# Attention phase: start-up schedule of the third block's normalisation, turn and copy, with a new PSUM place for the clock-keeping matmuls

A Trainium2 kernel in raw Bass, reviewed for correctness before it was run.

## The reference

~~~python
import numpy as np
import jax
import jax.numpy as jnp
def _softmax(x, axis=-1):
    return jax.nn.softmax(x, axis=axis)
def _gelu(x):
    return jax.nn.gelu(x, approximate=True)
def _silu(x):
    return jax.nn.silu(x)
def _sigmoid(x):
    return jax.nn.sigmoid(x)
def _layernorm(x, axis=-1, eps=1e-05):
    m = jnp.mean(x, axis=axis, keepdims=True)
    v = jnp.var(x, axis=axis, keepdims=True)
    return (x - m) / jnp.sqrt(v + eps)
def _scatter_add(tgt, idx, src, axis=0):
    return tgt.at[idx].add(src)
def _segment_sum(src, seg, n):
    return jax.ops.segment_sum(src, seg, n)
kernel_name = 'mk_seq_preln_d2_jaxref_r8_32ae03'
def setup_inputs(seed: int=0):
    np.random.seed(seed)
    _w = jnp.asarray
    def _L0_attn_setup():
        import jax, jax.numpy as jnp
        import numpy as np
        B, T, FEATS, HEAD = (2, 256, 256, 16)
        DIM_HEAD = FEATS // HEAD
        EPS = float(jnp.finfo(jnp.float32).eps)
        def _rms_norm(u, g):
            return u * jax.lax.rsqrt(jnp.mean(u * u, axis=-1, keepdims=True) + EPS) * g
        key = jax.random.key(seed)
        kx, kw = jax.random.split(key)
        x = jax.random.normal(kx, (B, T, FEATS), dtype=jnp.float32)
        W = jax.random.normal(kw, (FEATS, FEATS), dtype=jnp.float32) / np.sqrt(FEATS)
        g1 = jnp.ones((DIM_HEAD,), dtype=jnp.float32)
        g2 = jnp.ones((DIM_HEAD,), dtype=jnp.float32)
        g3 = jnp.ones((DIM_HEAD,), dtype=jnp.float32)
        return {'x': x, 'W': W, 'g1': g1, 'g2': g2, 'g3': g3}
    _L0_attn_in = _L0_attn_setup()
    def _L0_ffn_setup():
        import jax, jax.numpy as jnp
        import numpy as np
        B, S, D = (2, 512, 256)
        H = 512
        HS = H // 2
        E = 4
        TOPK = 2
        SCALE = 0.02
        def _swiglu(xt, wu, wg, wd):
            return jax.nn.silu(xt @ wu.T) * (xt @ wg.T) @ wd.T
        key = jax.random.key(seed)
        ks = jax.random.split(key, 8)
        return {'x': jax.random.normal(ks[0], (B, S, D), dtype=jnp.float32), 'gate_w': jax.random.normal(ks[1], (E, D), dtype=jnp.float32) * SCALE, 'w1': jax.random.normal(ks[2], (E, H, D), dtype=jnp.float32) * SCALE, 'w3': jax.random.normal(ks[3], (E, H, D), dtype=jnp.float32) * SCALE, 'w2': jax.random.normal(ks[4], (E, D, H), dtype=jnp.float32) * SCALE, 'sw1': jax.random.normal(ks[5], (HS, D), dtype=jnp.float32) * SCALE, 'sw3': jax.random.normal(ks[6], (HS, D), dtype=jnp.float32) * SCALE, 'sw2': jax.random.normal(ks[7], (D, HS), dtype=jnp.float32) * SCALE}
    _L0_ffn_in = _L0_ffn_setup()
    def _L1_attn_setup():
        import jax, jax.numpy as jnp
        import numpy as np
        B, T, D = (4, 512, 256)
        LAYER_ID, N_LAYERS = (0, 12)
        LN_EPS = 1e-05
        def _wkv(w, u, k, v):
            Bb, Tt, Dd = k.shape
            neg_ew = -jnp.exp(w)
            def step(carry, kv):
                aa, bb, pp = carry
                kt, vt = kv
                qt = jnp.maximum(pp, kt + u)
                e1 = jnp.exp(pp - qt)
                e2 = jnp.exp(kt + u - qt)
                out = (e1 * aa + e2 * vt) / (e1 * bb + e2)
                pp_new = jnp.maximum(pp + neg_ew, kt)
                f1 = jnp.exp(pp - pp_new)
                f2 = jnp.exp(kt - pp_new)
                return ((f1 * aa + f2 * vt, f1 * bb + f2, pp_new), out)
            init = (jnp.zeros((Bb, Dd), k.dtype), jnp.zeros((Bb, Dd), k.dtype), jnp.full((Bb, Dd), -1e+38, k.dtype))
            kT = jnp.swapaxes(k, 0, 1)
            vT = jnp.swapaxes(v, 0, 1)
            _, outT = jax.lax.scan(step, init, (kT, vT))
            return jnp.swapaxes(outT, 0, 1)
        key = jax.random.key(seed)
        ks = jax.random.split(key, 9)
        s = 0.02
        x = jax.random.normal(ks[0], (B, T, D), jnp.float32)
        Wk = jax.random.normal(ks[1], (D, D), jnp.float32) * s
        Wv = jax.random.normal(ks[2], (D, D), jnp.float32) * s
        Wr = jax.random.normal(ks[3], (D, D), jnp.float32) * s
        Wo = jax.random.normal(ks[4], (D, D), jnp.float32) * s
        tm_k = jax.random.uniform(ks[5], (1, 1, D), jnp.float32)
        tm_v = jax.random.uniform(ks[6], (1, 1, D), jnp.float32)
        tm_r = jax.random.uniform(ks[7], (1, 1, D), jnp.float32)
        ratio_0_to_1 = LAYER_ID / max(N_LAYERS - 1, 1)
        ratio_1_to_almost_0 = 1.0 - LAYER_ID / N_LAYERS
        i = jnp.arange(D, dtype=jnp.float32)
        time_decay = -5.0 + 8.0 * (i / (D - 1)) ** (0.7 + 1.3 * ratio_0_to_1)
        zigzag = (jnp.arange(D) % 3 - 1).astype(jnp.float32) * ratio_1_to_almost_0
        time_first = jnp.full((D,), jnp.log(jnp.float32(0.3))) + zigzag
        ln_g = jnp.ones((D,), jnp.float32)
        ln_b = jnp.zeros((D,), jnp.float32)
        return {'x': x, 'Wk': Wk, 'Wv': Wv, 'Wr': Wr, 'Wo': Wo, 'tm_k': tm_k, 'tm_v': tm_v, 'tm_r': tm_r, 'time_decay': time_decay, 'time_first': time_first, 'ln_g': ln_g, 'ln_b': ln_b}
    _L1_attn_in = _L1_attn_setup()
    def _L1_ffn_setup():
        import jax, jax.numpy as jnp
        import numpy as np
        NUM_EXPERTS = 8
        TOP_K = 2
        key = jax.random.key(seed)
        ks = jax.random.split(key, 7)
        B, S, H, I, E = (4, 256, 256, 256, NUM_EXPERTS)
        sc = 0.02
        return {'hidden_states': jax.random.normal(ks[0], (B, S, H), dtype=jnp.float32), 'gate_w': jax.random.normal(ks[1], (E, H), dtype=jnp.float32) * sc, 'gate_b': jax.random.normal(ks[2], (E,), dtype=jnp.float32) * sc, 'w1': jax.random.normal(ks[3], (E, 2 * I, H), dtype=jnp.float32) * sc, 'b1': jax.random.normal(ks[4], (E, 2 * I), dtype=jnp.float32) * sc, 'w2': jax.random.normal(ks[5], (E, H, I), dtype=jnp.float32) * sc, 'b2': jax.random.normal(ks[6], (E, H), dtype=jnp.float32) * sc}
    _L1_ffn_in = _L1_ffn_setup()
    _d = {'L0_attn_x': _L0_attn_in['x'], 'L0_attn_W': _L0_attn_in['W'], 'L0_attn_g1': _L0_attn_in['g1'], 'L0_attn_g2': _L0_attn_in['g2'], 'L0_attn_g3': _L0_attn_in['g3'], 'L0_ffn_gate_w': _L0_ffn_in['gate_w'], 'L0_ffn_w1': _L0_ffn_in['w1'], 'L0_ffn_w3': _L0_ffn_in['w3'], 'L0_ffn_w2': _L0_ffn_in['w2'], 'L0_ffn_sw1': _L0_ffn_in['sw1'], 'L0_ffn_sw3': _L0_ffn_in['sw3'], 'L0_ffn_sw2': _L0_ffn_in['sw2'], 'L1_attn_Wk': _L1_attn_in['Wk'], 'L1_attn_Wv': _L1_attn_in['Wv'], 'L1_attn_Wr': _L1_attn_in['Wr'], 'L1_attn_Wo': _L1_attn_in['Wo'], 'L1_attn_tm_k': _L1_attn_in['tm_k'], 'L1_attn_tm_v': _L1_attn_in['tm_v'], 'L1_attn_tm_r': _L1_attn_in['tm_r'], 'L1_attn_time_decay': _L1_attn_in['time_decay'], 'L1_attn_time_first': _L1_attn_in['time_first'], 'L1_attn_ln_g': _L1_attn_in['ln_g'], 'L1_attn_ln_b': _L1_attn_in['ln_b'], 'L1_ffn_gate_w': _L1_ffn_in['gate_w'], 'L1_ffn_gate_b': _L1_ffn_in['gate_b'], 'L1_ffn_w1': _L1_ffn_in['w1'], 'L1_ffn_b1': _L1_ffn_in['b1'], 'L1_ffn_w2': _L1_ffn_in['w2'], 'L1_ffn_b2': _L1_ffn_in['b2']}
    _x0 = _d['L0_attn_x']
    _d['L0_attn_x'] = jax.random.normal(jax.random.fold_in(jax.random.key(seed), 1), (8, 256, 256), dtype=_x0.dtype)
    del _x0
    return _d
def reference(L0_attn_x, L0_attn_W, L0_attn_g1, L0_attn_g2, L0_attn_g3, L0_ffn_gate_w, L0_ffn_w1, L0_ffn_w3, L0_ffn_w2, L0_ffn_sw1, L0_ffn_sw3, L0_ffn_sw2, L1_attn_Wk, L1_attn_Wv, L1_attn_Wr, L1_attn_Wo, L1_attn_tm_k, L1_attn_tm_v, L1_attn_tm_r, L1_attn_time_decay, L1_attn_time_first, L1_attn_ln_g, L1_attn_ln_b, L1_ffn_gate_w, L1_ffn_gate_b, L1_ffn_w1, L1_ffn_b1, L1_ffn_w2, L1_ffn_b2):
    def _L0_attn_ref(x, W, g1, g2, g3):
        import jax, jax.numpy as jnp
        import numpy as np
        B, T, FEATS, HEAD = (2, 256, 256, 16)
        DIM_HEAD = FEATS // HEAD
        EPS = float(jnp.finfo(jnp.float32).eps)
        def _rms_norm(u, g):
            return u * jax.lax.rsqrt(jnp.mean(u * u, axis=-1, keepdims=True) + EPS) * g
        Bb, Tt, C = x.shape
        sqrt_d = jnp.asarray(DIM_HEAD ** 0.5, dtype=x.dtype)
        w = (x @ W.T).reshape(Bb, Tt, HEAD, DIM_HEAD).transpose(0, 2, 1, 3)
        q = _rms_norm(w, g1)
        k = _rms_norm(w, g2)
        v = _rms_norm(w, g3)
        att = jnp.einsum('bhid,bhjd->bhij', q, k) / sqrt_d
        score = jax.nn.softmax(att, axis=-1) + jax.nn.softmax(att, axis=-2)
        y = jnp.einsum('bhij,bhjd->bihd', score, v).reshape(Bb, Tt, C)
        return y @ W
    def _L0_ffn_ref(x, gate_w, w1, w3, w2, sw1, sw3, sw2):
        import jax, jax.numpy as jnp
        import numpy as np
        B, S, D = (2, 512, 256)
        H = 512
        HS = H // 2
        E = 4
        TOPK = 2
        SCALE = 0.02
        def _swiglu(xt, wu, wg, wd):
            return jax.nn.silu(xt @ wu.T) * (xt @ wg.T) @ wd.T
        orig_shape = x.shape
        xt = x.reshape(-1, orig_shape[-1])
        T = xt.shape[0]
        logits = xt @ gate_w.T
        probs = jax.nn.softmax(logits, axis=-1)
        topk_weight, topk_idx = jax.lax.top_k(probs, TOPK)
        rows = jnp.arange(T)[:, None]
        combine = jnp.zeros((T, E), dtype=x.dtype).at[rows, topk_idx].add(topk_weight)
        y = jnp.zeros_like(xt)
        for e in range(E):
            y = y + combine[:, e:e + 1] * _swiglu(xt, w1[e], w3[e], w2[e])
        y = y + _swiglu(xt, sw1, sw3, sw2)
        return y.reshape(orig_shape)
    def _L1_attn_ref(x, Wk, Wv, Wr, Wo, tm_k, tm_v, tm_r, time_decay, time_first, ln_g, ln_b):
        import jax, jax.numpy as jnp
        import numpy as np
        B, T, D = (4, 512, 256)
        LAYER_ID, N_LAYERS = (0, 12)
        LN_EPS = 1e-05
        def _wkv(w, u, k, v):
            Bb, Tt, Dd = k.shape
            neg_ew = -jnp.exp(w)
            def step(carry, kv):
                aa, bb, pp = carry
                kt, vt = kv
                qt = jnp.maximum(pp, kt + u)
                e1 = jnp.exp(pp - qt)
                e2 = jnp.exp(kt + u - qt)
                out = (e1 * aa + e2 * vt) / (e1 * bb + e2)
                pp_new = jnp.maximum(pp + neg_ew, kt)
                f1 = jnp.exp(pp - pp_new)
                f2 = jnp.exp(kt - pp_new)
                return ((f1 * aa + f2 * vt, f1 * bb + f2, pp_new), out)
            init = (jnp.zeros((Bb, Dd), k.dtype), jnp.zeros((Bb, Dd), k.dtype), jnp.full((Bb, Dd), -1e+38, k.dtype))
            kT = jnp.swapaxes(k, 0, 1)
            vT = jnp.swapaxes(v, 0, 1)
            _, outT = jax.lax.scan(step, init, (kT, vT))
            return jnp.swapaxes(outT, 0, 1)
        xs = jnp.pad(x, ((0, 0), (1, 0), (0, 0)))[:, :-1, :]
        xk = x * tm_k + xs * (1.0 - tm_k)
        xv = x * tm_v + xs * (1.0 - tm_v)
        xr = x * tm_r + xs * (1.0 - tm_r)
        k = jnp.einsum('btd,ed->bte', xk, Wk)
        v = jnp.einsum('btd,ed->bte', xv, Wv)
        r = jax.nn.sigmoid(jnp.einsum('btd,ed->bte', xr, Wr))
        wkv = _wkv(time_decay, time_first, k, v)
        mu = jnp.mean(wkv, axis=-1, keepdims=True)
        var = jnp.mean(jnp.square(wkv - mu), axis=-1, keepdims=True)
        ln = (wkv - mu) * jax.lax.rsqrt(var + LN_EPS) * ln_g + ln_b
        rwkv = r * ln
        return jnp.einsum('btd,ed->bte', rwkv, Wo)
    def _L1_ffn_ref(hidden_states, gate_w, gate_b, w1, b1, w2, b2):
        import jax, jax.numpy as jnp
        import numpy as np
        NUM_EXPERTS = 8
        TOP_K = 2
        B, S, H = hidden_states.shape
        x = hidden_states.reshape(-1, H)
        logits = x @ gate_w.T + gate_b
        top_vals, top_idx = jax.lax.top_k(logits, TOP_K)
        routing = jax.nn.softmax(top_vals.astype(jnp.float32), axis=-1).astype(x.dtype)
        out = jnp.zeros_like(x)
        E = w1.shape[0]
        for e in range(E):
            h = x @ w1[e].T + b1[e]
            x_glu = h[:, 0::2]
            x_lin = h[:, 1::2]
            y = x_glu * jax.nn.sigmoid(1.702 * x_glu) * (x_lin + 1.0)
            ye = y @ w2[e].T + b2[e]
            we = jnp.sum(routing * (top_idx == e), axis=-1)
            out = out + ye * we[:, None]
        return out.reshape(B, S, H)
    x = L0_attn_x
    x = x + _L0_attn_ref(_layernorm(x, axis=-1), L0_attn_W, L0_attn_g1, L0_attn_g2, L0_attn_g3)
    x = x + _L0_ffn_ref(_layernorm(x, axis=-1), L0_ffn_gate_w, L0_ffn_w1, L0_ffn_w3, L0_ffn_w2, L0_ffn_sw1, L0_ffn_sw3, L0_ffn_sw2)
    x = x + _L1_attn_ref(_layernorm(x, axis=-1), L1_attn_Wk, L1_attn_Wv, L1_attn_Wr, L1_attn_Wo, L1_attn_tm_k, L1_attn_tm_v, L1_attn_tm_r, L1_attn_time_decay, L1_attn_time_first, L1_attn_ln_g, L1_attn_ln_b)
    x = x + _L1_ffn_ref(_layernorm(x, axis=-1), L1_ffn_gate_w, L1_ffn_gate_b, L1_ffn_w1, L1_ffn_b1, L1_ffn_w2, L1_ffn_b2)
    return x
_drawn_inputs = setup_inputs
def setup_inputs(seed=0):
    import zlib
    import numpy as np
    out = dict(_drawn_inputs(seed))
    spreads = {'L0_attn_g1': (1.0, 0.2),
     'L0_attn_g2': (1.0, 0.2),
     'L0_attn_g3': (1.0, 0.2),
     'L1_attn_ln_g': (1.0, 0.6),
     'L1_attn_ln_b': (0.0, 0.8)}
    factors = {'L0_ffn_gate_w': 8.0,
     'L0_ffn_w1': 8.0,
     'L0_ffn_w3': 8.0,
     'L0_ffn_w2': 8.0,
     'L0_ffn_sw1': 6.039,
     'L0_ffn_sw3': 5.949,
     'L0_ffn_sw2': 6.0,
     'L1_attn_Wk': 2.711,
     'L1_attn_Wr': 4.589,
     'L1_attn_tm_k': 8.0,
     'L1_attn_tm_v': 5.875,
     'L1_attn_tm_r': 8.0,
     'L1_attn_time_decay': 8.0,
     'L1_attn_time_first': 8.0,
     'L1_ffn_gate_w': 2.669,
     'L1_ffn_gate_b': 8.0,
     'L1_ffn_b1': 8.0,
     'L1_ffn_b2': 7.046}
    for name, (base, spread) in spreads.items():
        noise = np.random.default_rng([zlib.crc32(name.encode()), seed]).standard_normal(out[name].shape)
        drawn = base * np.exp(spread * noise) if base else spread * noise
        out[name] = jnp.asarray(drawn.astype(out[name].dtype))
    for name, factor in factors.items():
        out[name] = (out[name] * factor).astype(out[name].dtype)
    return out
~~~

## The kernel before

This version passed the check below.

Parts that the change does not touch are left out, as marked.

~~~python
from contextlib import ExitStack, contextmanager
import numpy as np
import concourse.bass as bass
from concourse import mybir
ALU = mybir.AluOpType
ACT = mybir.ActivationFunctionType
F32 = mybir.dt.float32
F32R = mybir.dt.float32r
AX_X = mybir.AxisListType.X
P = 128
B, T, D = 8, 256, 256
TOK = B * T
NT = TOK // P
KB = D // P
S = T // P
NH, DH = 16, 16
NP = NH // 2
LN_EPS = 1e-5
RMS_EPS = 1.1920928955078125e-07
def f32(ap):
    return ap.bitcast(F32)
def at_least(eng, semaphore, value):
    if not (isinstance(value, int) and value <= 0):
        eng.wait_ge(semaphore, value)
def upto(value, most):
    return min(value, most) if isinstance(value, int) else value
def split_product(pe, out, lhs, rhs, k_blocks):
    steps = [(a, c, k) for k in range(k_blocks) for a, c in ((0, 0), (0, 1), (1, 0))]
# ... lines 29 to 33 left out
def shared_memory(nc, ctx):
    m = Names()
    sb = lambda name, shape, dt=F32: ctx.enter_context(nc.sbuf_tensor(name, shape, dt))
# ... lines 37 to 51 left out
    m.banks = ctx.enter_context(nc.psum_tensor("banks", [P, 8, 512], F32))
    return m
def attention_phase(nc, m, A, ctx, k, first_inputs):
    SMALL_BOUND = 60.0
    NQ, QH = 4, 4
    NB = QH * S
    SUMS_ON_DVE = NB - S
    I32 = mybir.dt.int32
    sb = lambda name, shape, dt=F32: ctx.enter_context(nc.sbuf_tensor(f"a_{name}", shape, dt))
    sem = lambda name: nc.alloc_semaphore(f"a_{name}")
# ... lines 62 to 77 left out
    ebuf = sb("e", [P, 3, NB, T])
    ssum, rs = sb("ssum", [P, 2, NH * S]), sb("rs", [P, 2, NH * S])
    row_max, neg_max = sb("row_max", [P, 2, NB]), sb("neg_max", [P, 2, NB])
    turned = sb("turned", [P, NB, T])
    outt = sb("outt", [P, 2, T])
    ytmp, ytok = sb("ytmp", [P, S, QH, DH]), sb("ytok", [P, 2, S, D])
    yt = sb("yt", [P, KB, T])
    (x_rest, wt_here, g_here, w_here, id_zero, id_ready, half_ready, upper_ready, iota_done,
     prep, gq_ready, col_ready, xn_ready, xt_in, xt_ready, wt_in, wt_ready, ms_in, ms_ready, rr_found, rr_ready, rr_in,
     u_ready, v_in, v_ready, q_first, q_ready, s_ready, max_found, max_ready, exp_done, turned_in, turned_ready, sum_done, rs_done,
     vr_ready, av_done, outt_ready, yraw_in, ytmp_done, ytok_done, yt_in, yt_ready, proj_in, x1_done, bn_done, aggr_done,
     eps_done, rstd_done, row_done, mean_done, w_ready) = (
        sem(n) for n in
        "x_rest wt_here g_here w_here id_zero id_ready half_ready upper_ready iota_done "
        "prep gq_ready col_ready xn_ready xt_in xt_ready wt_in wt_ready ms_in ms_ready rr_found rr_ready rr_in "
        "u_ready v_in v_ready q_first q_ready s_ready max_found max_ready exp_done turned_in turned_ready sum_done rs_done "
        "vr_ready av_done outt_ready yraw_in ytmp_done ytok_done yt_in yt_ready proj_in x1_done bn_done aggr_done "
        "eps_done rstd_done row_done mean_done w_ready".split())
    cols_here, sq_first = sem("cols_here"), sem("sq_first")
    x_first = [sem(f"x{b}_here") for b in range(2)]
    first_here = sem("first_here")
    early_normed, early_in, early_turned, early_stored = (
        sem(n) for n in "early_normed early_in early_turned early_stored".split())
    own, early = m.banks[:, 0, :], m.banks[:, 1, :]
    busy = m.banks[:, 7, 0:T]
    squares = lambda b: own if b == 0 else early
    av = lambda n: m.banks[:, 2 + n % 2, 0:T]
    yraw = lambda n: m.banks[:, 2 + n % 2, T:2 * T]
    scores = m.banks[:, 4:8, :].rearrange("p i (s t) -> p i s t", s=S)
    halves = lambda b: range(KB) if b == 0 else (None,)
    whole = lambda b: b + 2 if b >= 0 else 0
    reached = lambda b, k: whole(b) if k is None else k + 1
    by_head = lambda tile, z: tile[:, z].rearrange("p (s k i e) r d -> p k e s i r d", s=S, k=KB, i=QH)
    def prologue(w):
        w.norm(0)
        w.turn_x(0)
        w.keep_clock(1)
        w.copy_x(0)
        for c in range(KB):
            w.heads(0, c)
        w.keep_clock(1)
    def schedule(w):
        w.level(1)
        w.columns()
        w.norm(1)
        w.copy_w(0)
        w.mean_sq(0)
        w.root(0)
        w.turn_x(1)
        w.copy_x(1)
        for c in range(KB):
            w.heads(1, c)
        w.keep_clock(1)
        for b in range(2, 5):
            w.level(b)
        w.norm(2)
        w.spread(0, 0)
        w.scale_u(0, 0)
        w.keep_clock(2)
        w.make_q(0, 0)
        w.score(0)
        for b in range(5, B):
            w.level(b)
        w.copy_w(1)
        w.mean_sq(1)
        w.root(1)
        w.spread(0, 1)
        w.scale_u(0, 1)
        w.turn_u(0)
        w.take_v(0)
        w.turn_x(2)
        w.roots()
        for b in range(B):
            for p in range(NQ):
                n = NQ * b + p
                w.exps(n)
                if n == 0:
                    w.make_q(0, 1)
                if n == 2:
                    w.fold()
                w.turn_e(n)
                w.sums(n)
                if n + 1 < NQ * B:
                    w.score(n + 1)
                w.ratio(n)
                if n > 0:
                    w.take_out(n - 1)
                    w.rows(n - 1)
                    w.collect(n - 1)
                if p == (b == 0) and b + 1 < B:
                    w.spread(b + 1, None)
                    w.scale_u(b + 1, None)
                if p == 1 + (b == 0) and b + 1 < B:
                    w.turn_u(b + 1)
                    w.take_v(b + 1)
                    w.make_q(b + 1, None)
                    if b + 3 < B:
                        w.norm(b + 3)
                if p == 0 and b + 2 < B:
                    w.copy_x(b + 2)
                    w.heads(b + 2, 0)
                if p == 1 and b + 2 < B:
                    w.heads(b + 2, 1)
                if p == 2:
                    if b + 2 < B:
                        w.copy_w(b + 2)
                        w.mean_sq(b + 2)
                        w.root(b + 2)
                    if b > 0:
                        w.turn_y(b - 1)
                    if b > 1:
                        w.stats(b - 2)
                if p == 3:
                    if b > 0:
                        w.copy_y(b - 1)
                        w.project(b - 1)
                    if b + 3 < B:
                        w.turn_x(b + 3)
                    if b > 0:
                        w.add(b - 1, None)
                w.av(n)
                if b == B - 2:
                    w.early_norm(p)
# ... lines 201 to 209 left out
        w.project(B - 1)
        w.early_turn(3)
        for c in range(EARLY):
            w.early_gates(c)
        w.stats(B - 2)
        for s in range(S):
            w.add(B - 1, s)
        w.stats(B - 1)
    def either(eng, work):
        eng.wait_ge(gq_ready, 1)
        large = eng.value_load(is_large[0:1, 0:1], min_val=0, max_val=1)
        with eng.If(large < 1):
            schedule(work(False))
        with eng.Else():
            schedule(work(True))
    class Work:
        def __init__(self, maxima):
            self.maxima = maxima
        def level(self, b): pass
        def roots(self): pass
        def columns(self): pass
        def fold(self): pass
        def keep_clock(self, times): pass
        def norm(self, b): pass
        def turn_x(self, b): pass
        def copy_x(self, b): pass
        def heads(self, b, c): pass
        def copy_w(self, b): pass
        def mean_sq(self, b): pass
        def root(self, b): pass
        def spread(self, b, k): pass
        def scale_u(self, b, k): pass
        def make_q(self, b, k): pass
        def turn_u(self, b): pass
        def take_v(self, b): pass
        def score(self, n): pass
        def exps(self, n): pass
        def turn_e(self, n): pass
        def sums(self, n): pass
        def ratio(self, n): pass
        def av(self, n): pass
        def take_out(self, n): pass
        def rows(self, n): pass
        def collect(self, n): pass
        def turn_y(self, b): pass
        def copy_y(self, b): pass
        def project(self, b): pass
        def add(self, b, s): pass
        def stats(self, b): pass
# ... lines 259 to 291 left out
    def _(pe):
        class PE(Work):
            def turn_x(self, b):
                pe.wait_ge(xn_ready, b + 1)
                at_least(pe, ms_ready, b)
# ... lines 297 to 301 left out
                last.then_inc(xt_in, 1)
            def keep_clock(self, times):
                for _ in range(times):
                    pe.matmul(busy, m.neg_half[:, 0:P], m.neg_half[:, 0:T], start=True, stop=True)
            def heads(self, b, c):
                pe.wait_ge(xt_ready, b + 1)
# ... lines 308 to 343 left out
            def score(self, n):
                b, k, e = n // NQ, n % NQ // 2, n % 2
                if b == 0 and e == 0:
                    pe.wait_ge(q_first, k + 1)
                elif n % NQ == 0:
# ... lines 349 to 352 left out
                for s in range(S):
                    for i in range(QH):
                        rows = slice(32 * i, 32 * i + 32)
                        last = pe.matmul(scores[:, i, s, :], qt[rows, b % 2, e, k, s * P:(s + 1) * P],
                                         ut[rows, b % 2, k, :], start=True, stop=True)
# ... lines 358 to 367 left out
            def av(self, n):
# ... lines 369 to 374 left out
                for s in range(S):
                    for j, (values, side) in enumerate(sides):
                        for i in range(QH):
                            head = s * NH + k * NH // KB + 2 * i + e
                            last = pe.matmul(av(n)[32 * i:32 * i + 32, :],
                                             values[:, b % 2, head, :, :].rearrange("p r d -> p (r d)"),
                                             side[:, S * i + s, :], start=(s == 0 and j == 0),
                                             stop=(s == S - 1 and j == len(sides) - 1), skip_group_check=True)
                last.then_inc(av_done, 1)
            def rows(self, n):
# ... lines 385 to 388 left out
            def turn_y(self, b):
                pe.wait_ge(ytok_done, NQ * b + NQ)
                pe.wait_ge(v_ready, min(b + 3, B))
                for k in range(KB):
                    for s in range(S):
# ... lines 394 to 405 left out
            def early_turn(self, c):
# ... lines 407 to 409 left out
                for kb in range(KB):
                    for s in range(S):
                        last = pe.transpose(m.banks[:, 4 + c, (kb * S + s) * P:(kb * S + s + 1) * P],
                                            k.xn[:, S * c + s, kb * P:(kb + 1) * P], m.ident[:])
                last.then_inc(early_in, 1)
# ... lines 415 to 421 left out
        pe.wait_ge(half_ready, 1)
        first.keep_clock(8)
        pe.wait_ge(id_ready, 1)
        prologue(first)
        either(pe, PE)
    @block.scalar
    def _(act):
        class Act(Work):
# ... lines 430 to 486 left out
            def early_turn(self, c):
                act.wait_ge(early_in, c + 1)
                act.activation(k.xt[:, c].rearrange("p k t -> p (k t)"), m.banks[:, 4 + c, :], ACT.Copy).then_inc(early_turned, 1)
        act.preload_act_table(ACT.Exp)
        prologue(Act(None))
        either(act, Act)
    @block.vector
    def _(dve):
        class Dve(Work):
            def __init__(self, maxima):
                self.maxima = maxima
                self.counted, self.steps = 1, 4
            def level(self, b):
                if b < 2:
                    dve.wait_ge(x_first[b], 16)
                elif b == 2:
                    dve.wait_ge(x_rest, 16)
                self.aggregate(b)
            def aggregate(self, b):
                two = slice(S * b, S * b + S)
                for t in range(S * b, S * b + S):
                    last = dve.bn_stats(m.bn6[:, t, :], m.x_res[:, t, :])
                last.then_inc(bn_done, 1)
                self.counted += 1
                dve.wait_ge(bn_done, self.counted)
                for t in range(S * b, S * b + S):
                    last = dve.bn_aggr(m.mv[:, t, :], m.bn6[:, t, :])
                last.then_inc(aggr_done, 1)
                dve.wait_ge(aggr_done, self.counted)
                dve.tensor_scalar(m.var_eps[:, two], m.mv[:, two, 1], LN_EPS, None, ALU.add).then_inc(eps_done, 1)
            def stats(self, b):
                dve.wait_ge(x1_done, b + 1 if b + 1 < B else B - 1 + S)
                self.aggregate(b)
            def norm(self, b):
                if b > 1:
                    return
                dve.wait_ge(rstd_done, b + 1)
                at_least(dve, xt_in, b)
                for s in range(S):
                    t = S * b + s
                    last = dve.tensor_scalar(xn[:, s, :], m.x_res[:, t, :], m.mv[:, t, 0:1], m.rstd[:, t:t + 1],
                                             ALU.subtract, ALU.mult)
                last.then_inc(xn_ready, 1)
            def columns(self):
                dve.wait_ge(row_done, 1)
                dve.wait_ge(cols_here, 16)
                self.then(dve.tensor_tensor(gq_col[:], g_cols[:, 0:1], g_cols[:, 1:2], ALU.mult))
                self.then(dve.tensor_scalar(gq_col[:], gq_col[:], float(DH) ** -0.5, None, ALU.mult))
                self.then(dve.tensor_scalar(odd_i[:], row_i[:], DH, None, ALU.bitwise_and))
                self.then(dve.tensor_copy(odd_f[:], odd_i[:]))
                self.then(dve.scalar_tensor_tensor(out=gq_of[:, 1:2], in0=odd_f[:], scalar=1.0 / DH, in1=gq_col[:],
                                                   op0=ALU.mult, op1=ALU.mult))
                dve.tensor_tensor(gq_of[:, 0:1], gq_col[:], gq_of[:, 1:2], ALU.subtract).then_inc(col_ready, 1)
                if self.maxima:
                    dve.memset(vv[:, :, :, 1, :], 0.0)
                    self.then(dve.memset(vs[:], 0.0))
            def fold(self):
                dve.wait_ge(w_here, 16)
                for k in range(KB):
# ... lines 546 to 584 left out
            def ratio(self, n):
# ... lines 586 to 588 left out
                dve.wait_ge(exp_done, 2 * n + 2)
                here = slice(NB * p, NB * p + NB)
                dve.reciprocal(rs[:, b % 2, here], ssum[:, b % 2, here]).then_inc(rs_done, 1)
                dve.wait_ge(rs_done, n + 1)
# ... lines 593 to 623 left out
                self.maxima = None
                self.counted = self.steps = 0
        dve.wait_ge(iota_done, 6)
        dve.wait_ge(upper_ready, 1)
        for name, to in (("count_up", m.count_up), ("group_starts", m.group_starts), ("token", m.token),
                         ("neg_row", m.neg_row), ("f0", m.expert_less["f0"]), ("f1", m.expert_less["f1"])):
            dve.tensor_copy(to[:], ints[name][:])
        dve.tensor_copy(m.ones_r[:], m.ones[:])
        start = Start()
        start.level(0)
        prologue(start)
        dve.wait_ge(g_here, 32)
        start.then(dve.scalar_tensor_tensor(out=gq[:], in0=g1[:], scalar=float(DH) ** -0.5, in1=g2[:],
                                            op0=ALU.mult, op1=ALU.mult))
        start.then(dve.scalar_tensor_tensor(out=abs_gq[:], in0=gq[:], scalar=-1.0, in1=gq[:], op0=ALU.mult, op1=ALU.max))
        start.then(dve.tensor_reduce(most_gq[:], abs_gq[:], AX_X, ALU.max))
        start.then(dve.tensor_scalar(bound_large[:], most_gq[:], float(DH), SMALL_BOUND, ALU.mult, ALU.is_gt))
        dve.tensor_copy(is_large[:], bound_large[:]).then_inc(gq_ready, 1)
        either(dve, Dve)
    @block.gpsimd
    def _(pool):
        class Pool(Work):
            def deviations(self, two):
                pool.tensor_tensor(m.rstd[:, two], m.var_eps[:, two], m.neg_half[:, two], ALU.pow).then_inc(rstd_done, 1)
            def norm(self, b):
                if b < 3:
                    pool.wait_ge(eps_done, b + 1)
                    self.deviations(slice(S * b, S * b + S))
                if b < 2:
                    return
                pool.wait_ge(rstd_done, min(b + 1, 4))
                at_least(pool, xt_in, b)
                for s in range(S):
                    t = S * b + s
                    last = pool.tensor_scalar(xn[:, s, :], m.x_res[:, t, :], m.mv[:, t, 0:1],
                                              m.rstd[:, t:t + 1], ALU.subtract, ALU.mult)
                last.then_inc(xn_ready, 1)
            def roots(self):
                pool.wait_ge(eps_done, B)
                self.deviations(slice(S * 3, NT))
            def stats(self, b):
                pool.wait_ge(eps_done, B + b + 1)
                self.deviations(slice(S * b, S * b + S))
            def root(self, b):
                pool.wait_ge(ms_ready, b + 1)
                for half in halves(b):
                    part = lambda tile: tile if half is None else tile.rearrange("p (s k h) -> p k s h", s=S, k=KB)[:, half]
                    pool.tensor_tensor(part(rr[:]), part(ms_eps[:]), part(m.neg_half[:, 0:S * NH]), ALU.pow).then_inc(rr_found, 1)
                    pool.wait_ge(rr_found, reached(b, half))
                    at_least(pool, rr_in, whole(b - 1))
                    if half is None:
                        wide = pool.tensor_copy(rr_wide[:], rr[:].unsqueeze(2).broadcast_to([P, S * NH, DH]))
                        wide.then_inc(rr_ready, 1)
                    else:
                        for s in range(S):
                            at = slice(s * NH + half * NH // KB, s * NH + (half + 1) * NH // KB)
                            wide = pool.tensor_copy(rr_wide[:, at, :], rr[:, at].unsqueeze(2).broadcast_to([P, NH // KB, DH]))
                        wide.then_inc(rr_ready, 1)
# ... lines 682 to 690 left out
            def early_norm(self, c):
                pool.wait_ge(rstd_done, 4 + c + 1)
                for t in range(S * c, S * c + S):
                    last = pool.tensor_scalar(k.xn[:, t, :], m.x_res[:, t, :], m.mv[:, t, 0:1], m.rstd[:, t:t + 1],
# ... lines 695 to 722 left out
EARLY = 4
def gate_products(pe, m, k, b):
    for s in range(S):
        at = (S * b + s) * k.experts
        for kb in range(KB):
            last = pe.matmul(m.banks[:, 1, at:at + k.experts], k.xt[:, b, kb, s * P:(s + 1) * P], k.gate[:, kb, :],
                             start=(kb == 0), stop=(kb == KB - 1))
    return last
# ... lines 731 to 738 left out
def mixture_memory(nc, v, ctx, side):
    k = Names()
    sb = lambda name, shape, dt=F32: ctx.enter_context(nc.sbuf_tensor(f"{v.tag}_{name}", shape, dt, side=side))
# ... lines 742 to 750 left out
    k.xn_dram = nc.dram_tensor(f"{v.tag}_xn", [TOK + 1, D], F32).ap()
    k.y_dram = nc.dram_tensor(f"{v.tag}_y", [2 * TOK + v.tiles * P, D], F32).ap()
    return k
def weight_part(nc, v, part, ctx, side):
    sb = lambda name, shape: ctx.enter_context(nc.sbuf_tensor(f"{v.tag}_{name}", shape, F32R, side=side))
    return ([sb(f"w13_{part}{kb}", [P, v.experts, 2 * v.hidden]) for kb in range(KB)],
            [sb(f"w2_{part}{hb}", [P, v.experts, D]) for hb in range(v.hb)])
def weight_units(v, k):
    AT_ONCE = 1024
# ... lines 760 to 772 left out
class Ranking:
    def __init__(self, nc, m, v, k, ctx):
        E, NTL = v.experts, v.tiles
        I32, F16 = mybir.dt.int32, mybir.dt.float16
        sb = lambda name, shape, dt=F32: ctx.enter_context(nc.sbuf_tensor(f"{v.tag}k_{name}", shape, dt))
        sem = lambda name: nc.alloc_semaphore(f"{v.tag}k_{name}")
# ... lines 779 to 794 left out
        (self.step, self.exponentials_done, self.picks, self.ranked, self.rows_ready, self.counted, self.named, self.planed,
         self.zeros_ready, self.tiles_known, self.first_plane, self.numbered) = (
            sem(n) for n in "step exponentials_done picks ranked rows_ready counted named planed "
            "zeros_ready tiles_known first_plane numbered".split())
        self.upto_psum, self.count_psum = m.banks[:, 0, 0:E * NT], m.banks[:, 1, 0:E * NT]
        self.named_psum, self.plane_psum = m.banks[:, 2, 0:NTL], m.banks[:, 0, 0:NTL]
    def clear(self, pool):
        pool.memset(self.zeros[:], 0.0).then_inc(self.zeros_ready, 1)
# ... lines 803 to 831 left out
class RankSteps:
    def __init__(self, rank, dve):
        self.k, self.m, self.v, self.t, self.dve, self.done = rank.k, rank.m, rank.v, rank, dve, 0
        E = rank.v.experts
# ... lines 836 to 843 left out
    def choose(self, c):
# ... lines 845 to 848 left out
        then(dve.tensor_tensor(t.eq[:], t.eq[:], self.over_t(self.m.expert_less[self.v.tag][:]), ALU.mult))
        then(dve.tensor_reduce(t.imin[:], self.e_last(t.eq[:]), AX_X, ALU.min))
        then(dve.tensor_tensor(t.oh[:, c], t.eq[:], over_e(t.imin[:]), ALU.is_equal))
        if c == 0:
# ... lines 853 to 894 left out
    def experts(self):
# ... lines 896 to 899 left out
        then(dve.tensor_reduce(t.ef[:], t.passed[:], AX_X, ALU.add))
        then(dve.tensor_scalar(t.ef[:], t.ef[:], float(E - 1), None, ALU.min))
        then(dve.tensor_copy(self.k.expert_of[:], t.ef[:]))
        self.k.experts_known = (t.step, self.done)
# ... lines 904 to 924 left out
def first_front(nc, m, v, k, ctx, block):
    E, HS = v.experts, k.shared_hidden
    HSB = HS // P
    sb = lambda name, shape, dt=F32: ctx.enter_context(nc.sbuf_tensor(f"{v.tag}r_{name}", shape, dt))
    sem = lambda name: nc.alloc_semaphore(f"{v.tag}r_{name}")
# ... lines 930 to 938 left out
    k.all_known = ((k.hi_done, k.all_parts), (k.lo_done, k.all_parts))
    glu = lambda c: m.banks[:, 3 + 2 * (c % 2), :]
    lin = lambda c: m.banks[:, 4 + 2 * (c % 2), :]
    result = m.banks[:, 7, :]
    @block.sync
    def _(sp):
# ... lines 945 to 955 left out
    def _(pe):
        def turn(b):
            pe.wait_ge(xn_ready, b - EARLY + 1)
            at_least(pe, xt_ready, b - EARLY - 1)
            for kb in range(KB):
                for s in range(S):
                    last = pe.transpose(m.banks[:, 2 * (b % 2), (kb * S + s) * P:(kb * S + s + 1) * P],
                                        xn[:, S * b + s, kb * P:(kb + 1) * P], m.ident[:])
            last.then_inc(xt_in, 1)
# ... lines 965 to 1007 left out
    def _(act):
        def take_x(b):
            act.wait_ge(xt_in, b - EARLY + 1)
            act.activation(xt[:, b].rearrange("p k t -> p (k t)"), m.banks[:, 2 * (b % 2), :], ACT.Copy).then_inc(xt_ready, 1)
        def take_high(n):
            hi, lo = parts[n]
# ... lines 1014 to 1045 left out
    def _(dve):
        def norm(b):
            for t in range(S * b, S * b + S):
                last = dve.tensor_scalar(xn[:, t, :], m.x_res[:, t, :], m.mv[:, t, 0:1], m.rstd[:, t:t + 1],
# ... lines 1050 to 1063 left out
        for b in range(EARLY, B):
            norm(b)
        take_low(dve, 0)
        take_low(dve, 1)
# ... lines 1068 to 1075 left out
        dve.wait_ge(logits_in, B - EARLY)
        dve.tensor_copy(k.logits[:], m.banks[:, 1, 0:NT * E].rearrange("p (t e) -> p e t", e=E)).then_inc(logits_ready, 1)
        dve.wait_ge(logits_ready, 1)
        steps = rank.Steps(dve)
# ... lines 1080 to 1102 left out
def second_front(nc, m, v, k, ctx, block):
    E = v.experts
    sem = lambda name: nc.alloc_semaphore(f"{v.tag}r_{name}")
# ... lines 1106 to 1109 left out
    AT_ROWS, BEFORE_LIST = 2, 2
# ... lines 1111 to 1114 left out
    neg_ident = ctx.enter_context(nc.sbuf_tensor(f"{v.tag}r_neg_ident", [P, P], F32))
    flat = lambda part: f32(part).rearrange("p e n -> p (e n)")
    left = lambda n: (m.banks[:, 4:6, :] if n == 1 else m.banks[:, 6:8, :]).rearrange("p b n -> p (b n)")
    @block.gpsimd
    def _(pool):
# ... lines 1120 to 1125 left out
    def _(pe):
        def take_left(n):
# ... lines 1128 to 1130 left out
            for half in range(2):
                cols = slice(512 * half, 512 * half + 512)
                pe.matmul(left(n)[:, cols], m.ident[:], flat(lo)[:, cols], start=True, stop=False)
                last = pe.matmul(left(n)[:, cols], neg_ident[:], flat(hi)[:, cols], start=False, stop=True)
# ... lines 1135 to 1171 left out
    def _(dve):
        dve.tensor_tensor(k.logits[:], m.banks[:, 3, 0:NT * E].rearrange("p (t e) -> p e t", e=E),
                          k.gate_b[:].unsqueeze(2).broadcast_to([P, E, NT]), ALU.add).then_inc(logits_ready, 1)
        dve.wait_ge(logits_ready, 1)
# ... lines 1176 to 1189 left out
def expert_phase(nc, m, v, k, ctx, block, A, r):
    HB, NTL, HID = v.hb, v.tiles, v.hidden
    GB, YB, SCATTER_LAG = 6, 8, 3
    sb = lambda name, shape, dt=F32: ctx.enter_context(nc.sbuf_tensor(f"{v.tag}x_{name}", shape, dt))
    sem = lambda name: nc.alloc_semaphore(f"{v.tag}x_{name}")
# ... lines 1195 to 1208 left out
    PREPARE_FROM = 4
    U = 2 * HID // 512
    up_banks = lambda t: m.banks[:, U * (t % 2):U * (t % 2) + U, :].rearrange("p b n -> p (b n)")
    glu = lambda t: up_banks(t)[:, 0:HID]
    lin = lambda t: up_banks(t)[:, HID:2 * HID]
    x_turned = lambda t: m.banks[:, 4 + t % 2, 0:D]
    h_turned = m.banks[:, 6, 0:HID]
    y_banks = (7, 3) if U == 1 else (7,)
    y_psum = lambda t: m.banks[:, y_banks[t % len(y_banks)], 0:D]
    def schedule(w):
        w.turn_x(0)
        w.turn_x(1)
        w.pick(0)
        w.up(0)
        w.pick(1)
        w.turn_x(2)
        for t in range(NTL):
            if t + 1 < NTL:
# ... lines 1227 to 1230 left out
            if t + 3 < NTL:
                w.turn_x(t + 3)
            if t > 0:
                w.down(t - 1)
        w.down(NTL - 1)
    @block.gpsimd
    def _(pool):
# ... lines 1238 to 1246 left out
        for t in range(NTL + SCATTER_LAG):
            if t + GB < NTL:
                gather(t + GB)
            if t >= SCATTER_LAG:
                done = t - SCATTER_LAG
                pool.wait_ge(y_done, done + 1)
                pool.indirect_dma_start(k.y_dram, bass.IndirectOffsetOnAxis(ap=k.slot_of[:, done:done + 1], axis=0),
                                        yout[:, done % YB, :], None).then_inc(scattered[done % YB], 16)
            if r and t == SCATTER_LAG:
                pool.memset(r.cen_other[:], -1.0 / D)
                pool.memset(r.mean_of[:], 1.0 / D).then_inc(r_edges, 1)
# ... lines 1258 to 1274 left out
    def _(pe):
        class PE:
            expert = {}
            def turn_x(self, t):
                pe.wait_ge(gathered[t % GB], 16 * (t // GB + 1))
                at_least(pe, xtl, t - 1)
# ... lines 1281 to 1285 left out
            def up(self, t):
# ... lines 1287 to 1294 left out
                for u in range(U):
                    out, cols = up_banks(t)[:, u * 512:(u + 1) * 512], slice(u * 512, (u + 1) * 512)
                    steps = [(kb, c, a) for kb in range(KB) for c in range(2) for a in range(2 - c)]
                    for i, (kb, c, a) in enumerate(steps):
# ... lines 1299 to 1310 left out
            def down(self, t):
# ... lines 1312 to 1319 left out
                for i, (hb, c, a) in enumerate(steps):
                    last = pe.matmul(y_psum(t), ht[a][:, t % 2, hb * P:(hb + 1) * P], k.weights[c][1][hb][:, e, :],
                                     start=(i == 0 and not v.lin_bias), stop=(i == len(steps) - 1))
                last.then_inc(down_done, 1)
        pe.wait_ge(*k.experts_known)
        schedule(PE())
    @block.scalar
    def _(act):
        class Act:
            def pick(self, t): pass
            def turn_x(self, t):
                act.wait_ge(xt_in_psum, t + 1)
                at_least(act, up_done, t - 1)
# ... lines 1333 to 1344 left out
            def turn_h(self, t):
                act.wait_ge(ht_in_psum, t + 1)
                at_least(act, down_done, t - 1)
                act.activation(ht_hi[:, t % 2, :], h_turned, ACT.Copy, scale=0.5).then_inc(hth, 1)
                if v.lin_bias and t + 1 < NTL:
                    self.tanh(t + 1)
            def down(self, t):
                act.wait_ge(down_done, t + 1)
                at_least(act, scattered[t % YB], 16 * (t // YB))
                act.activation(yout[:, t % YB, :], y_psum(t), ACT.Copy).then_inc(y_done, 1)
                if r and t == PREPARE_FROM - 1:
                    act.wait_ge(r_loaded, 16 * 11)
                    act.activation(r.grown[:], r.decay[:], ACT.Exp).then_inc(decay_grown, 1)
        schedule(Act())
    @block.vector
    def _(dve):
        class Dve:
            expert = {}
            def pick(self, t):
                if v.lin_bias:
                    self.expert[t] = dve.value_load(k.expert_of[0:1, t:t + 1], min_val=0, max_val=v.experts - 1)
            def turn_x(self, t):
                dve.wait_ge(xth, t + 1)
                at_least(dve, up_done, t - 1)
# ... lines 1369 to 1390 left out
            def turn_h(self, t):
                dve.wait_ge(hth, t + 1)
                at_least(dve, down_done, t - 1)
                dve.scalar_tensor_tensor(out=ht_lo[:, t % 2, :], in0=h_turned, scalar=0.5, in1=f32(ht_hi[:, t % 2, :]),
                                         op0=ALU.mult, op1=ALU.subtract).then_inc(htl, 1)
                if v.lin_bias and t + 1 < NTL:
                    self.gated(t + 1)
            def down(self, t):
# ... lines 1399 to 1421 left out
def planes_phase(nc, m, v, k, out, ctx, block):
    sb = lambda name, shape, dt=F32: ctx.enter_context(nc.sbuf_tensor(f"{v.tag}c_{name}", shape, dt))
    sem = lambda name: nc.alloc_semaphore(f"{v.tag}c_{name}")
# ... lines 1425 to 1457 left out
def rwkv_memory(nc, ctx):
    EB = KB
    r = Names()
    sb = lambda name, shape, dt=F32: ctx.enter_context(nc.sbuf_tensor("r_" + name, shape, dt))
# ... lines 1462 to 1468 left out
def rwkv_phase(nc, m, r, k, ctx, block, A, v, later):
    EB = KB
    NEVER = -1e38
    YB = 4
    sb = lambda name, shape, dt=F32: ctx.enter_context(nc.sbuf_tensor("r_" + name, shape, dt))
    sem = lambda name: nc.alloc_semaphore("r_" + name)
    y = sb("y", [P, 2, YB * S, D])
    y_at = lambda b: slice(b % YB * S, b % YB * S + S)
    late_x = lambda c: y[:, c // YB, y_at(c), :]
    spare = sb("spare", [1, D])
# ... lines 1479 to 1488 left out
    names = ("edges second_weighed first_added added stats_done mv_done ve_in_done root_done neg_mean_ready "
             "xn_ready xt_in_psum xt_ready r_done k_done v_done th_done s1_done k_ready ku_ready v_ready "
             "top_done less_done sc_done dif_done rel_done ex_done f2v_done e2v_done scan_done e1a_done num_done "
             "e1b_done den_done rden_done wkv_done centred sq_done rw_done shifted shift_added var_done ve_done rstd_done "
             "out_done x_done bn_done aggr_done eps_done next_rstd next_mean "
             "late_xn late_in late_xt late_logits spare_zero late_stored")
# ... lines 1495 to 1502 left out
    def schedule(w):
# ... lines 1504 to 1521 left out
        IN_GAP = 4
# ... lines 1523 to 1584 left out
    class Work:
# ... lines 1586 to 1588 left out
        def root(self, b): pass
        def norm(self, b): pass
        def turn(self, b): pass
        def take_x(self, b): pass
# ... lines 1593 to 1605 left out
        def project(self, b): pass
        def deviate(self, b): pass
        def vary(self, b): pass
        def add(self, b): pass
# ... lines 1610 to 1647 left out
    def _(pe):
        class PE(Work):
# ... lines 1650 to 1685 left out
            def project(self, b):
# ... lines 1687 to 1692 left out
                last.then_inc(done["out_done"], 1)
            def deviate(self, b):
                pe.wait_ge(done["sq_done"], b + 1)
                at_least(pe, done["ve_done"], b)
# ... lines 1697 to 1726 left out
    def _(act):
        class Act(Work):
            def weigh(self, b):
# ... lines 1730 to 1733 left out
                last.then_inc(done["second_weighed"], 1)
            def norm(self, b):
                act.wait_ge(done["neg_mean_ready"], b + 1)
                at_least(act, done["xt_in_psum"], b)
# ... lines 1738 to 1798 left out
    def _(dve):
        class Dve(Work):
# ... lines 1801 to 1879 left out
            def add(self, b):
                dve.wait_ge(done["out_done"], b + 1)
                dve.wait_ge(done["rstd_done"], b + 1)
                dve.wait_ge(done["shift_added"], b + 1)
                for s in range(S):
# ... lines 1885 to 1892 left out
            def level(self, b):
# ... lines 1894 to 1899 left out
                dve.tensor_scalar(less_mean[:, two], m.mv[:, two, 0], -1.0, None, ALU.mult)
                dve.tensor_scalar(m.var_eps[:, two], m.mv[:, two, 1], LN_EPS, None, ALU.add).then_inc(done["eps_done"], 1)
        schedule(Dve())
    @block.gpsimd
    def _(pool):
        class Pool(Work):
# ... lines 1906 to 1923 left out
            def vary(self, b):
                pool.wait_ge(done["ve_done"], b + 1)
                at_least(pool, done["x_done"], b)
                pool.tensor_tensor(rstd[:], ve[:], m.neg_half[:, 0:S], ALU.pow).then_inc(done["rstd_done"], 1)
            def divide(self, b):
                pool.wait_ge(done["den_done"], b + 1)
# ... lines 1930 to 1935 left out
            def level(self, b):
                two = slice(S * b, S * b + S)
                pool.wait_ge(done["eps_done"], b + 1)
                pool.tensor_tensor(m.rstd[:, two], m.var_eps[:, two], m.neg_half[:, 0:S], ALU.pow).then_inc(done["next_rstd"], 1)
                pool.wait_ge(done["next_rstd"], b + 1)
# ... lines 1941 to 1968 left out
def first_weights(nc, v, k, ctx, early):
    sb = lambda name, shape: ctx.enter_context(nc.sbuf_tensor(f"{v.tag}_{name}", shape, F32, side="right"))
# ... lines 1971 to 1974 left out
    left = lambda name, shape: early.enter_context(nc.sbuf_tensor(f"{v.tag}_{name}", shape, F32))
# ... lines 1976 to 2000 left out
def laid_out(inputs):
# ... lines 2002 to 2004 left out
    a = {
# ... lines 2006 to 2008 left out
        "L0_attn_g_cols": np.stack([np.tile(i[f"L0_attn_g{n}"], P // DH) for n in (1, 2, 3)], axis=1),
# ... lines 2010 to 2023 left out
def kernel(**inputs):
# ... lines 2025 to 2028 left out
    A = {name[3:]: nc.dram_tensor(name, a.shape, mybir.dt.from_np(a.dtype), kind="ExternalInput").ap()
         for name, a in arrays.items()}
    out = nc.dram_tensor("out_x", (TOK, D), F32, kind="ExternalOutput").ap()
# ... lines 2032 to 2035 left out
~~~

## The change

The change shortens the way to the first attention scores. Block 2's normalisation moves from the Pool engine to the Vector engine and runs just before the main loop, with its reciprocal deviation computed earlier by a new `deviate(2)` step. `turn_x(2)` and `roots()` move into the first trips of the loop, and `copy_x(2)` and `heads(2, 0)` move from its first trip to its second, where the engines have room. Two more clock-keeping matmuls run before the loop, and `busy` moves from bank 7 to bank 3 so that they do not touch scores already in PSUM.

~~~diff
--- before.py
+++ after.py
@@ -98,9 +98,9 @@
     first_here = sem("first_here")
     early_normed, early_in, early_turned, early_stored = (
         sem(n) for n in "early_normed early_in early_turned early_stored".split())
     own, early = m.banks[:, 0, :], m.banks[:, 1, :]
-    busy = m.banks[:, 7, 0:T]
+    busy = m.banks[:, 3, 0:T]
     squares = lambda b: own if b == 0 else early
     av = lambda n: m.banks[:, 2 + n % 2, 0:T]
     yraw = lambda n: m.banks[:, 2 + n % 2, T:2 * T]
     scores = m.banks[:, 4:8, :].rearrange("p i (s t) -> p i s t", s=S)
@@ -127,11 +127,11 @@
         w.copy_x(1)
         for c in range(KB):
             w.heads(1, c)
         w.keep_clock(1)
+        w.deviate(2)
         for b in range(2, 5):
             w.level(b)
-        w.norm(2)
         w.spread(0, 0)
         w.scale_u(0, 0)
         w.keep_clock(2)
         w.make_q(0, 0)
@@ -144,10 +144,10 @@
         w.spread(0, 1)
         w.scale_u(0, 1)
         w.turn_u(0)
         w.take_v(0)
-        w.turn_x(2)
-        w.roots()
+        w.norm(2)
+        w.keep_clock(2)
         for b in range(B):
             for p in range(NQ):
                 n = NQ * b + p
                 w.exps(n)
@@ -158,8 +158,10 @@
                 w.turn_e(n)
                 w.sums(n)
                 if n + 1 < NQ * B:
                     w.score(n + 1)
+                if n == 0:
+                    w.turn_x(2)
                 w.ratio(n)
                 if n > 0:
                     w.take_out(n - 1)
                     w.rows(n - 1)
@@ -170,11 +172,13 @@
                 if p == 1 + (b == 0) and b + 1 < B:
                     w.turn_u(b + 1)
                     w.take_v(b + 1)
                     w.make_q(b + 1, None)
+                    if b == 0:
+                        w.roots()
                     if b + 3 < B:
                         w.norm(b + 3)
-                if p == 0 and b + 2 < B:
+                if p == (b == 0) and b + 2 < B:
                     w.copy_x(b + 2)
                     w.heads(b + 2, 0)
                 if p == 1 and b + 2 < B:
                     w.heads(b + 2, 1)
@@ -230,8 +234,9 @@
         def columns(self): pass
         def fold(self): pass
         def keep_clock(self, times): pass
         def norm(self, b): pass
+        def deviate(self, b): pass
         def turn_x(self, b): pass
         def copy_x(self, b): pass
         def heads(self, b, c): pass
         def copy_w(self, b): pass
@@ -517,9 +522,9 @@
             def stats(self, b):
                 dve.wait_ge(x1_done, b + 1 if b + 1 < B else B - 1 + S)
                 self.aggregate(b)
             def norm(self, b):
-                if b > 1:
+                if b > 2:
                     return
                 dve.wait_ge(rstd_done, b + 1)
                 at_least(dve, xt_in, b)
                 for s in range(S):
@@ -644,15 +649,17 @@
     def _(pool):
         class Pool(Work):
             def deviations(self, two):
                 pool.tensor_tensor(m.rstd[:, two], m.var_eps[:, two], m.neg_half[:, two], ALU.pow).then_inc(rstd_done, 1)
+            def deviate(self, b):
+                pool.wait_ge(eps_done, b + 1)
+                self.deviations(slice(S * b, S * b + S))
             def norm(self, b):
+                if b < 2:
+                    self.deviate(b)
                 if b < 3:
-                    pool.wait_ge(eps_done, b + 1)
-                    self.deviations(slice(S * b, S * b + S))
-                if b < 2:
                     return
-                pool.wait_ge(rstd_done, min(b + 1, 4))
+                pool.wait_ge(rstd_done, 4)
                 at_least(pool, xt_in, b)
                 for s in range(S):
                     t = S * b + s
                     last = pool.tensor_scalar(xn[:, s, :], m.x_res[:, t, :], m.mv[:, t, 0:1],
~~~

## The check

The check is the build for the chip, then a run in the instruction-level simulator with its race detector on. The run must end, and the outputs must be finite and agree with the reference within bounds. The ways it can end:

A. it passes
B. a data race: two accesses to the same memory (SBUF, PSUM or DRAM) that nothing orders, a PSUM bank conflict among them
C. a semaphore race: a wait that different increments can meet, or an increment or clear that is not ordered with a wait and can change what the wait sees
D. deadlock or hang: instructions wait on each other for ever, whether the build finds the cycle, the simulator stops, or the run times out
E. NaN or inf turns up in an output or on the way
F. wrong values: finite, but they differ from the reference by more than the check allows
G. a read of memory that was never written or still holds another tile's data, or an access out of bounds
H. the build refuses the kernel: no space, an operand or instruction that the hardware rules do not allow, or a check of the builder such as low-precision accumulation
I. the chip stops the program with an error

## The review, before the run

**`busy` in bank 3.** This is the riskiest edit. `score(0)` now precedes a `keep_clock(2)`, and `scores` is `m.banks[:, 4:8, :]`, so the old bank 7 would have lost live scores.
- Bank 3 belongs to `av(n)` and `yraw(n)` for odd n. Its first real writer is `av(1)`, a PE matmul in the second trip, and every visible `keep_clock` runs before the loop.
- No visible code lets another engine read bank 3 before `av(1)`. PE issues both writes in order, and `av` begins with `start=(s == 0 and j == 0)`, so the leftovers are overwritten.
- The Trainium skill's PSUM page says two engines must not meet in one bank and quadrant. Before the loop only PE touches bank 3 in the visible code.
- The doubt is the hidden end of the schedule. A `keep_clock` there could meet a reader of `av(31)`, which is also in bank 3. The visible filler at that end is `early_turn`.

**`rstd_done`.** Only Pool increments it.
- `deviate(0)`, `deviate(1)` and `deviate(2)` give 1, 2 and 3 after `eps_done` reaches 1, 2 and 3. `roots` gives 4 after `eps_done` reaches 8, and `stats(b)` gives 5 + b.
- The Vector engine's `norm(2)` waits for 3. Pool's `norm(3)` waits for 4, and `roots` stands just before it at b = 0, p = 2.
- `early_norm(c)` still waits for 5 + c. Were Pool to reach 4 before the Vector engine tests for 3, it would be harmless with `wait_ge` and one incrementing engine.
- The slices are columns 4:6 for `deviate(2)` and 6:16 for `roots`, so nothing is missed or written twice.

**`xn` and `xn_ready`.** `xn` is one buffer.
- `norm(2)` on the Vector engine waits for `xt_in` ≥ 2, so PE has finished reading block 1. It then raises `xn_ready` to 3.
- `turn_x(2)` waits for 3 and raises `xt_in` to 3. Pool's `norm(3)` waits for `xt_in` ≥ 3 before it writes.
- The change of engine is thus ordered through PE, as it was one block earlier in the old version.
- `m.mv` for block 2 comes from the same Vector queue, with an `aggr_done` wait in between.

**`turn_x(2)` and its bank.** It still waits for `ms_ready` ≥ 2, so the squares of block 1 are consumed. The visible code suggests block b + 2 works in `early` while spread, turned u and projection use `own`. `spread(1)`, `copy_x(2)`, `heads(2, 0)` now has the order that later blocks already use.

**Deadlock.** All engines walk one schedule, so it suffices that each wait points backwards.
- `deviate(2)` stands before `level(2)` in the list, but Pool only waits there. The Vector engine needs nothing later from Pool to reach `level(2)`.
- `norm(2)` needs `deviate(2)` and `turn_x(1)`. `turn_x(2)` needs `norm(2)` and `mean_sq(1)`. `copy_x(2)` at n = 1 needs `turn_x(2)` at n = 0. `norm(3)` at n = 2 needs `turn_x(2)` and `roots`. All are earlier.
- Nothing visible between the old and new places of `copy_x(2)` needs block 2.

**Trip conditions.** `p == (b == 0)` gives p = 1 for b = 0 and p = 0 otherwise. `copy_x(2)`, `heads(2, 0)`, `heads(2, 1)` each run once, in order, in trip n = 1. `roots` runs once.

**Later reuse.** `stats(b)` rewrites `var_eps` and `rstd` for its block from b = 2 on. Pool's earlier reads reach those writes through `norm(3)` and PE. The Vector engine's reads precede its own later `eps_done` increments.

**Numerics and space.** The same `tensor_scalar` subtract and multiply in fp32 runs on another engine. No tile is added. `Work` gains a default `deviate`, so no engine lacks the method.

Least trust: bank 3 for `busy`, because the unseen lines could use banks 2 and 3 during start-up or call `keep_clock` late.

A 89%, B 4%, C 1%, D 3%, E 0.5%, F 1.5%, G 0.5%, H 0.3%, I 0.2%

Forecast: A

## The result

The version failed with a data race.

~~~text
RaceCondition: Single-core race (core 0)
WRITE(a_rr) without proper synchronization with prior op READ(a_rr) which is Pool instruction #27, but this WRITE is only synchronized with Pool instructions through #26.
Prior Instruction I-5657 :  PL TensorCopy wait:S[a_rr_found]>=2 out=[dt.float32@a_rr_wide_set+128:[[512, 128], [1, 128]]] in=[dt.float32@a_rr_set+8:[[32, 128], [1, 8], [0, 16]]] 
Current Instruction I-5662 :  PL TensorTensor wait:S[a_ms_ready]>=2 out=[dt.float32@a_rr_set:[[32, 128], [1, 32]]] in=[dt.float32@a_ms_eps_set:[[32, 128], [1, 32]], dt.float32@neg_half_set:[[512, 128], [1, 32]]] op=AluOpType.pow  update:S[a_rr_found]++1
~~~

## The repair

A later version passed the same check. Against the failing version:

~~~diff
--- before.py
+++ after.py
@@ -667,18 +667,19 @@
                 last.then_inc(xn_ready, 1)
             def roots(self):
                 pool.wait_ge(eps_done, B)
                 self.deviations(slice(S * 3, NT))
             def stats(self, b):
                 pool.wait_ge(eps_done, B + b + 1)
                 self.deviations(slice(S * b, S * b + S))
             def root(self, b):
                 pool.wait_ge(ms_ready, b + 1)
+                at_least(pool, rr_ready, whole(b - 1))
                 for half in halves(b):
                     part = lambda tile: tile if half is None else tile.rearrange("p (s k h) -> p k s h", s=S, k=KB)[:, half]
                     pool.tensor_tensor(part(rr[:]), part(ms_eps[:]), part(m.neg_half[:, 0:S * NH]), ALU.pow).then_inc(rr_found, 1)
                     pool.wait_ge(rr_found, reached(b, half))
                     at_least(pool, rr_in, whole(b - 1))
                     if half is None:
                         wide = pool.tensor_copy(rr_wide[:], rr[:].unsqueeze(2).broadcast_to([P, S * NH, DH]))
                         wide.then_inc(rr_ready, 1)
                     else:
~~~

## Why

**The fault.** `rr` has no block index, so every `root(b)` overwrites it. In `root(0)`, `halves(0)` runs two halves. Each half does a pow into `rr`, waits on `rr_found`, then makes two copies from `rr` into `rr_wide`, and only the second copy (s = 1) increments `rr_ready`. In `root(1)` the first write is the pow into the whole of `rr`, guarded only by `pool.wait_ge(ms_ready, b + 1)`.

**The two instructions.** The prior one reads `a_rr_set+8` with 8 elements, writes `a_rr_wide_set+128`, and waits for `a_rr_found` >= 2. That is half = 1, s = 0 of `root(0)`: `at` is `slice(8, 16)`, 8 × 16 = 128, and `reached(0, 1)` is 2. The current one writes all 32 columns and waits for `a_ms_ready` >= 2, so it is the pow of `root(1)`.

The wait for `rr_found` >= 2 covers the pow of half 1, directly before the copy. This fits "only synchronized with Pool instructions through #26" with the copy as #27. Nothing after that wait shows the copies of half 1 to be complete. The s = 1 copy, which reads columns 24 to 31, is exposed in the same way.

**What used to order them.** In the passing version Pool's `norm(2)` stood between `root(0)` and `root(1)`. It issued `deviations` for block 2, behind the copies, and then ran `pool.wait_ge(rstd_done, min(b + 1, 4))`, which is 3. Only Pool increments `rstd_done`, so reaching 3 meant that this later Pool instruction had finished. By the message's counting, "through" an instruction number, that covers the copies before it.

The change puts `deviate(2)` in that place. It issues the same pow but has no wait on `rstd_done`. The actual `norm(2)` moves to the Vector engine and behind `root(1)`. Pool's next wait on `rstd_done`, the 4 in `norm(3)`, also comes after `root(1)`.

**Why the other waits do not help.**
- `eps_done` in `deviate(2)` comes from the Vector engine's `level` and depends on no `rr` copy.
- `ms_ready` >= 2 belongs to block 1's squares. Its producer is in lines left out, and the message shows that it carries no order past #26. In the schedule only `spread(0, 0)`, the first half, precedes `mean_sq(1)`; `spread(0, 1)` follows `root(1)`.
- `at_least(pool, rr_in, whole(b - 1))` stands after the pow, so it protects `rr_wide` and not `rr`.

**The repair.** It adds one line, `at_least(pool, rr_ready, whole(b - 1))`, before the pow. For b = 1 it waits for 2, which the last copy of half 1 supplies. For later blocks it waits for b + 1, which equals the 2 from block 0 plus one for each block since. For b = 0, `whole(-1)` is 0 and no wait is issued. All these increments come from earlier Pool instructions, so the wait cannot block for ever.

This cures the cause: the write is now ordered after the reads, for every block, and no longer depends on a wait meant for `rstd`. It is the only difference shown between the failing and the passing version. The move of `busy`, the extra `keep_clock`, and the new places of `turn_x(2)`, `copy_x(2)`, `heads(2, 0)` and `roots()` stayed as they were. They have no part in this race.

**Not settled.** Restoring a wait for `rstd_done` >= 3 inside `deviate(2)` should also remove the race; not run. Whether the reordering would have exposed `rr` at any block after block 1 is not shown, since the report names one pair.

## On a chip

Probably only the checker objects: every access to `rr` here keeps to its own partition, and the Trainium skill's GPSIMD page says that each Q7 core serves its own 16 partitions and starts the next instruction as soon as it finishes its share of the last. That page warns of reads across cores, which this is not, but it does not state that an unwaited overwrite on the same core is safe, and nothing shown ran on a chip.

## The review in hindsight

The gap is in the `rstd_done` item, whose own counts hold. It counted the values 1, 2, 3, 4 and 5 + b, checked the slices, and ended with "nothing is missed or written twice." It treated `rstd_done` as protecting only the `rstd` columns and did not mention that Pool's wait for 3 was gone. What else Pool's own wait for 3 had been ordering was never asked.

Neither `root` nor `rr` appears in the review; `roots`, which it names, is a different step. The deadlock item observed that at `deviate(2)` "Pool only waits there", meaning on `eps_done`, without noting that Pool no longer waits for its own work at that point.

The visible code was enough to raise the suspicion. Pool's visible sequence is now the copies of `root(0)`, `deviate(2)`, then `root(1)`. `root(0)` ends with copies that read `rr[:, at]`, and `root(1)` begins with a pow into `part(rr[:])`. Between them the only visible waits are on `eps_done` and `ms_ready`, and the `rr_in` wait comes after the pow. The producer of `ms_ready` is left out, so the step from suspicion to certainty needed the run. The review's main doubt was bank 3, which was not the fault.

## What to carry to other kernels

When a step moves to another engine, list the waits that leave the old engine's stream, and ask for each what earlier instructions of that same engine it was also proving complete. By the detector's counting, a wait on a semaphore that one of the engine's own compute instructions increments also covers that engine's earlier compute instructions (but not, by itself, a DMA it issued), so a single buffer may be relying on it by accident. For each buffer that is reused without an index, look for a wait on each engine's last reader placed before the first overwrite; a wait that stands after that overwrite does not protect it. The race detector demanded this here even between two instructions of one engine, Pool.
